# A change to a kernel

A Trainium2 kernel in raw Bass. Each change is traced through the code before it is run; then its result is given, and at the end why.

## The inputs

The reference program's inputs, by name, type and shape:

~~~text
x: float32 [16, 128, 1024]
ctx_4096: float32 [16, 128, 1024]
L0_xattn_Wq: float32 [512, 128]
L0_xattn_Wk: float32 [512, 128]
L0_xattn_Wv: float32 [512, 128]
L0_xattn_Wo: float32 [128, 512]
L0_xattn_bo: float32 [128]
L0_xattn_g: float32 [1, 128, 1]
L0_ffn_qweight: int32 [512, 1024]
L0_ffn_scales: float32 [1024, 1]
L0_ffn_zeros: float32 [1024, 1]
L0_ffn_bias: float32 [1024]
~~~

## The kernel

This version passes the check below. Parts that the changes do not touch are left out, as marked.

~~~python
from contextlib import ExitStack
import numpy as np
import concourse.bass as bass
from concourse import mybir
F32 = mybir.dt.float32
F32R = mybir.dt.float32r
F16 = mybir.dt.float16
BF16 = mybir.dt.bfloat16
I32 = mybir.dt.int32
ALU = mybir.AluOpType
ACT = mybir.ActivationFunctionType
AX_X = mybir.AxisListType.X
P = 128
BANK = 512
STEPS = 8
LN_EPS = 1e-5
NORM_FLOOR_SQ = 1e-24
# ... lines 18 to 23 stand in the diff
    NB, DIM, N = x.shape
    HID = wq.shape[0]
    DH = 64
    HEADS = HID // DH
    HC = HID // P
    TC = N // P
    HALVES = N // BANK
    OUT = qweight.shape[1]
    RC = qweight.shape[0] // P
    assert DIM == P and TC == STEPS and HC == 4 and OUT == N and 2 * RC == TC
    q_scale = DH ** -0.5
    g_scale = float(np.sqrt(DIM))
    with ExitStack() as ctx:
        def sb(name, shape, dt=F32):
            return ctx.enter_context(nc.sbuf_tensor(name, shape, dt))
        def psum(name, shape):
            return ctx.enter_context(nc.psum_tensor(name, shape, F32))
        def sem(name):
            return ctx.enter_context(nc.semaphore(name))
# ... lines 43 to 45 left out
        v_top = sb("v_top", [P, 1])
# ... lines 47 to 56 left out
        zero_bc = sb("zero_bc", [P, OUT])
        bias_bc = sb("bias_bc", [P, OUT])
        bo_col = sb("bo_col", [P, 1])
        gs_col = sb("gs_col", [P, 1])
        bogs_col = sb("bogs_col", [P, 1])
        x_in = [sb(f"x_in{s}", [P, N]) for s in range(2)]
        c_in = [sb(f"c_in{s}", [P, N]) for s in range(2)]
        x_res = sb("x_res", [P, N])
        xn = sb("xn", [P, N])
        xn_hi = [sb(f"xn_hi{s}", [P, N], F32R) for s in range(2)]
        xn_lo = [sb(f"xn_lo{s}", [P, N], F32R) for s in range(2)]
# ... lines 68 to 73 stand in the diff
        g_fit = sb("g_fit", [P, 1])
        g_undo = sb("g_undo", [P, 1])
        gs_undo = sb("gs_undo", [P, 1])
# ... lines 77 to 80 left out
        QR = 8
        q_exp = sb("q_exp", [P, QR, HID])
# ... lines 83 to 85 left out
        q_range = sb("q_range", [P, 2 * HEADS])
        k_exp = sb("k_exp", [P, 2, N])
# ... lines 88 to 94 stand in the diff
        q_lo = sb("q_lo", [P, STEPS, HC, P], F16)
        m_t = sb("m_t", [P, HID])
        g_hi = sb("g_hi", [P, HC, P], F16)
        g_lo = sb("g_lo", [P, HC, P], F16)
        og = sb("og", [P, N])
# ... lines 100 to 110 left out
        x2n = og[:].rearrange("p (t r) -> p t r", t=2)
        spare = sb("spare", [P, N])
        ident16 = sb("ident16", [P, P], BF16)
        rs_parts = sb("rs_parts", [P, 4, 32], BF16)
        rs_rest = sb("rs_rest", [P, 1])
# ... lines 116 to 132 stand in the diff
        wo_in = k_flat[:, 3 * HID:4 * HID]
        wo_t = k_flat[:, 4 * HID:5 * HID].rearrange("p (k o) -> p k o", k=HC)
        ps_q = psum("ps_q", [P, BANK])
        ps_k = psum("ps_k", [P, HALVES * BANK])
        ps_ta = psum("ps_ta", [P, BANK])
        ps_tb = psum("ps_tb", [P, BANK])
        ps_m = psum("ps_m", [P, BANK])
# ... lines 140 to 144 left out
        consts_made = sem("consts_made")
# ... lines 146 to 186 left out
        kexp_done = sem("kexp_done")
        tk_ready = sem("tk_ready")
        tk_moved = sem("tk_moved")
        tc_ready = sem("tc_ready")
        tc_moved = sem("tc_moved")
# ... lines 192 to 197 stand in the diff
        cabs_done = sem("cabs_done")
        cabs_ready = sem("cabs_ready")
        ctop_done = sem("ctop_done")
        fit_steps = sem("fit_steps")
# ... lines 202 to 225 left out
        x2hi_turned = sem("x2hi_turned")
        x2lo_turned = sem("x2lo_turned")
        x2hi_done = sem("x2hi_done")
        x2lo_done = sem("x2lo_done")
# ... lines 230 to 232 left out
        def begun(value):
            return not isinstance(value, int) or value > 0
# ... lines 235 to 252 left out
        def _(sp):
# ... lines 254 to 272 left out
            for m in range(RC):
                sp.dma_start(q_packed[m], qweight[m * P:(m + 1) * P, :]).then_inc(qw_loaded, 16)
            load_x(1, 1)
            load_c(1, 1)
            def turn_q(b, p, name):
                tok, turned, done, turned_sem = ((q_tok_hi, q_hi, qhi_done, qhi_turned) if name == "hi" else
                                                 (q_tok_lo, q_lo, qlo_done, qlo_turned))
                sp.wait_ge(done, 4 * b + p + 1)
                if b > 0:
# ... lines 282 to 302 stand in the diff
                if do_f and f < NB - 1:
                    sp.wait_ge(y_done, 2 * (f + 1))
                    sp.dma_start(out[f], y[:]).then_inc(y_stored, 16)
                elif do_f:
                    for h in range(2):
                        sp.wait_ge(y_done, 2 * f + h + 1)
                        sp.dma_start(halves(out[f])[h], halves(y)[h]).then_inc(y_stored, 16)
# ... lines 310 to 314 left out
            sp.wait_ge(y_stored, 16 * (NB + 1))
        @block.gpsimd
        def _(pool):
            nc.gpsimd.memset(ident[:], 0.0).then_inc(consts_made, 1)
            nc.gpsimd.memset(ones[:], 1.0).then_inc(consts_made, 1)
            nc.gpsimd.memset(neg_half[:], -0.5).then_inc(consts_made, 1)
            nc.gpsimd.memset(eps_col[:], LN_EPS).then_inc(consts_made, 1)
# ... lines 322 to 328 stand in the diff
            def iteration(i, s, do_n, do_a, do_c, do_f):
                n, a, c, f = i + 1, i, i - 1, i - 2
                def scale_q(b, p):
                    pair = q_exp[:, 2 * p:2 * p + 2, :].rearrange("p t (h d) -> p (t h) d", d=DH)
                    rec = q_rec[:, 2 * p:2 * p + 2, :].rearrange("p t h -> p (t h)")
                    pool.wait_ge(qrec_done, 4 * b + p + 1)
                    nc.gpsimd.tensor_tensor(rec, rec, q_range[:], ALU.mult).then_inc(qfit_done, 1)
                    pool.wait_ge(qfit_done, 4 * b + p + 1)
                    nc.gpsimd.tensor_tensor(pair, pair, rec.unsqueeze(2).to_broadcast([P, 2 * HEADS, DH]),
                                            ALU.mult).then_inc(qs_done, 1)
                def low_q(b, p):
# ... lines 340 to 342 left out
                    elif begun(16 * b):
# ... lines 344 to 349 stand in the diff
                for j in range(STEPS):
                    if j == 0 and do_f:
                        pool.wait_ge(stats2_done, f + 1)
                        if begun(f):
                            pool.wait_ge(x2n_done, f)
                        nc.gpsimd.tensor_tensor(ve2[:], mv2[:, 1:2], eps_col[:], ALU.add).then_inc(rstd2_steps, 1)
                        nc.gpsimd.tensor_tensor(nm2[:], mv2[:, 0:1], minus_col[:], ALU.mult).then_inc(rstd2_steps, 1)
                        pool.wait_ge(rstd2_steps, 4 * f + 1)
                        nc.gpsimd.tensor_tensor(rstd2[:], ve2[:], neg_half[:, 0:1], ALU.pow).then_inc(rstd2_steps, 1)
                        pool.wait_ge(rstd2_steps, 4 * f + 3)
# ... lines 360 to 367 stand in the diff
                        low_q(a, 0)
                    if j == 3 and do_n:
                        pool.wait_ge(chi_done, n + 1)
                        nc.gpsimd.tensor_tensor(c_lo[:], c_in[1 - s][:], c_hi[:].bitcast(F32),
                                                ALU.subtract).then_inc(clo_done, 1)
# ... lines 373 to 409 left out
        def _(act):
# ... lines 411 to 423 left out
            def set_up_ffn(j):
# ... lines 425 to 428 left out
                if 1 <= j < 4:
                    row = (scale_bc, zero_bc, bias_bc)[j - 1]
                    for h in range(HALVES):
                        act.wait_ge(rows_ready, 2 * (j - 1) + h + 1)
                        nc.scalar.activation(halves(row)[h], ps_o[h][:], ACT.Copy).then_inc(rows_moved, 1)
                if j > 0:
                    convert_nibble(j - 1)
            def iteration(i, s, do_n, do_a, do_c, do_f):
# ... lines 437 to 446 stand in the diff
                def high_q(b, p):
# ... lines 448 to 451 left out
                    elif begun(16 * b):
                        act.wait_ge(qhi_turned[p + 2], 16 * b)
                        act.wait_ge(qlo_done, 4 * b + p - 1)
                    nc.scalar.activation(q_tok_hi[p % 2][:], q_exp[:, 2 * p:2 * p + 2, :].rearrange("p t d -> p (t d)"),
# ... lines 456 to 474 stand in the diff
                    act.wait_ge(out_ready, 2 * c + h + 1)
# ... lines 476 to 482 stand in the diff
                        act.wait_ge(x2lo_done, f + 1)
                    nc.scalar.activation(halves(og)[h], ps_o[h][:], ACT.Identity, bias=bogs_col[:],
                                         scale=gs_undo[:]).then_inc(og_done, 1)
                if isinstance(i, int) and i == FIRST:
                    set_up()
                for j in range(STEPS):
                    if j == 4 and isinstance(i, int) and i == FIRST:
                        set_up_rest()
                    if j == 0 and do_c:
# ... lines 492 to 499 stand in the diff
                            nc.scalar.dma_start(x_res[:], x[c]).then_inc(xres_loaded, 16)
                    if j == 0 and (not isinstance(i, int) or 0 <= i < NB - 2):
# ... lines 502 to 505 left out
                        act.wait_ge(tc_ready, 2 * (i + 1))
                        nc.scalar.dma_start(c_in[s][:], ctx_in[i + 2]).then_inc(c_loaded[s], 16)
                    if j == 0 and do_f:
# ... lines 509 to 528 stand in the diff
                        nc.scalar.activation(rs_parts[:, 0:3, 0], rs2[:].to_broadcast([P, 3]), ACT.Copy).then_inc(rs_steps, 1)
                        act.wait_ge(rs_steps, 4 * f + 1)
                        nc.scalar.activation(rs_rest[:], rs_parts[:, 0, 0:1], ACT.Identity, bias=rs2[:],
                                             scale=-1.0).then_inc(rs_steps, 1)
                        act.wait_ge(rs_steps, 4 * f + 2)
                        nc.scalar.activation(rs_parts[:, 0:3, 1], rs_rest[:].to_broadcast([P, 3]),
                                             ACT.Copy).then_inc(rs_steps, 1)
# ... lines 536 to 573 stand in the diff
                        act.wait_ge(rows_mixed, 2)
                        nc.scalar.activation(ffn_rows[:], zero_bc[:], ACT.Copy).then_inc(rows_split, 1)
                    if isinstance(i, int) and i == 1 and j == 4:
                        act.wait_ge(rows_split, 2)
                        nc.scalar.activation(ffn_rows[32:64, :], bias_bc[32:64, :], ACT.Copy)
                        nc.scalar.activation(ffn_rows[64:96, :], bias_bc[64:96, :], ACT.Copy).then_inc(rows_split, 1)
# ... lines 580 to 585 left out
        def _(dve):
# ... lines 587 to 620 left out
            def set_up_late(k):
# ... lines 622 to 634 left out
                    dve.wait_ge(w_converted, k - 1)
# ... lines 636 to 641 stand in the diff
                n, a, c, f = i + 1, i, i - 1, i - 2
                def max_k(b, j):
                    dve.wait_ge(k_ready, 8 * b + 2 * j + 2)
                    if begun(4 * (b - 1) + j + 1):
                        dve.wait_ge(kexp_done, 4 * (b - 1) + j + 1)
                    nc.vector.tensor_reduce(k_nmax[:, j:j + 1], ps_k[:], op=ALU.max, axis=AX_X,
                                            negate=True).then_inc(kmax_done, 1)
                def shift_q(j):
                    heads = ps_q[:].rearrange("p (h d) -> p h d", h=HEADS)
                    dve.wait_ge(q_ready, 8 * a + j + 1)
                    nc.vector.tensor_reduce(q_nmax[:, j, :], heads, op=ALU.max, axis=AX_X,
                                            negate=True).then_inc(qmax_done, 1)
                    dve.wait_ge(qmax_done, 8 * a + j + 1)
                    if begun(4 * (a - 1) + j // 2 + 1):
                        dve.wait_ge(qlo_done, 4 * (a - 1) + j // 2 + 1)
                    nc.vector.tensor_tensor(q_exp[:, j, :].rearrange("p (h d) -> p h d", h=HEADS), heads,
                                            q_nmax[:, j, :].unsqueeze(2).to_broadcast([P, HEADS, DH]),
                                            ALU.add).then_inc(qsub_done, 1)
                def sum_q(b, p):
                    two = slice(2 * p, 2 * p + 2)
                    dve.wait_ge(qexp_done, 8 * b + 2 * p + 2)
                    nc.vector.tensor_reduce(q_sum[:, two, :], q_exp[:, two, :].rearrange("p t (h d) -> p t h d", h=HEADS),
# ... lines 664 to 684 stand in the diff
                        dve.wait_ge(y_stored, 16 * f)
                    ps_y = ps_q if h == 1 and not do_a else ps_m
                    nc.vector.tensor_tensor(halves(y)[h], ps_y[:], halves(scale_bc)[h],
                                            ALU.mult).then_inc(ymul_done, 1)
                if isinstance(i, int) and i == 0:
                    set_up_rows()
                for j in range(STEPS):
                    if j == 6 and do_f:
                        scale_y(1)
                    if j == 7 and do_c:
                        for h in range(HALVES):
                            dve.wait_ge(rb_ready, 2 * c + h + 1)
# ... lines 697 to 703 stand in the diff
                        dve.wait_ge(g_ready, c + 1)
                        if begun(2 * c):
                            dve.wait_ge(out_ready, 2 * c)
                        nc.vector.tensor_tensor(g_hi[:], ps_o[0][:].rearrange("p (c o) -> p c o", c=HC),
                                                k_rec[:].unsqueeze(2).to_broadcast([P, HC, P]),
                                                ALU.mult).then_inc(ghi_done, 1)
                        dve.wait_ge(ghi_done, c + 1)
                        for fc in range(HC):
                            nc.vector.scalar_tensor_tensor(out=g_lo[:, fc, :], in0=ps_o[0][:, fc * P:(fc + 1) * P],
# ... lines 713 to 726 stand in the diff
                        scale_y(0)
                    if j == 3 and do_n:
                        dve.wait_ge(c_loaded[1 - s], loads(n, 1 - s))
                        if begun(n):
# ... lines 731 to 735 left out
                    if j == 5 and do_n:
                        dve.wait_ge(x_loaded[1 - s], loads(n, 1 - s))
                        if begun(n):
                            dve.wait_ge(ve1_done, n)
                            dve.wait_ge(xn_done, n)
                        for h in range(HALVES):
# ... lines 742 to 748 stand in the diff
                        set_up()
                    if j == 6 and do_c:
                        dve.wait_ge(n2_ready, c + 1)
                        if begun(c):
                            dve.wait_ge(rn_done, c)
                        nc.vector.tensor_scalar(n2[:], ps_o[0][:, 0:TC], NORM_FLOOR_SQ, None,
                                                ALU.max).then_inc(n2_moved, 1)
# ... lines 756 to 761 stand in the diff
                        dve.wait_ge(rstd1_done, n + 1)
                        if begun(n):
                            dve.wait_ge(xnhi_done, n)
                            dve.wait_ge(xnlo_done, n)
                        nc.vector.tensor_scalar(xn[:], x_in[1 - s][:], mv1[:, 0:1], rstd1[:], ALU.subtract,
                                                ALU.mult).then_inc(xn_done, 1)
                    if isinstance(i, int) and i == 0:
                        set_up_late(j)
                    if isinstance(i, int) and i == 1 and j == 1:
                        set_up_mix()
# ... lines 772 to 777 stand in the diff
                    if j == 7 and do_c:
                        if begun(4 * c):
# ... lines 780 to 784 left out
                    if j == 7 and do_a:
                        dve.wait_ge(kexp_done, 4 * (a + 1))
                        nc.vector.reciprocal(k_rec[:], k_sum[:, s, :]).then_inc(krec_done, 1)
                    if j == 7 and do_c:
                        nc.vector.bn_aggr(mv2[:], stats2[:].rearrange("p a b -> p (a b)")).then_inc(stats2_done, 1)
# ... lines 790 to 796 stand in the diff
                    last = nc.tensor.transpose(ps[:, k * P:(k + 1) * P], w[:, k, :], ident[:])
            last.then_inc(wt_ready, 1)
            pe.wait_ge(wvo_loaded, 64)
            for k in range(HC):
                last = nc.tensor.transpose(ps_tb[:, k * P:(k + 1) * P], wo_in[:, k * P:(k + 1) * P], ident[:])
            last.then_inc(wt_ready, 1)
            pe.wait_ge(wlo_done, 2)
            def set_up_vo():
                pe.wait_ge(wot_moved, 1)
                for h in range(HEADS):
                    rows = slice(DH * (h % 2), DH * (h % 2) + DH)
                    last = nc.tensor.matmul(ps_o[h % 2][:, (h // 2) * P:(h // 2 + 1) * P], wv_in[rows, h // 2, :],
                                            wo_t[rows, h // 2, :], start=True, stop=True)
                last.then_inc(vo_ready, 1)
            def set_up_cols():
                pe.wait_ge(zero_steps, 4)
                for k in range(3):
                    last = nc.tensor.transpose(ps_m[:, k * TC:(k + 1) * TC], rows_in[:, k, :], ident[0:TC, 0:TC])
# ... lines 815 to 830 left out
            def iteration(i, s, do_n, do_a, do_c, do_f):
                n, a, c, f = i + 1, i, i - 1, i - 2
                def three(ps, lhs_hi, lhs_lo, rhs_hi, rhs_lo, start=True, stop=True):
                    nc.tensor.matmul(ps, lhs_lo, rhs_hi, start=start, stop=False)
                    nc.tensor.matmul(ps, lhs_hi, rhs_lo, start=False, stop=False)
                    return nc.tensor.matmul(ps, lhs_hi, rhs_hi, start=False, stop=stop)
                def project_k(b, j, parts=(0, 1)):
                    fc = slice(j * P, (j + 1) * P)
                    if j == 0:
                        pe.wait_ge(chi_done, b + 1)
                        pe.wait_ge(clo_done, b + 1)
                    if begun(4 * b + j):
                        pe.wait_ge(kexp_done, 4 * b + j)
                    for h in parts:
                        three(halves(ps_k)[h], wk_hi[:, fc], wk_lo[:, fc], halves(c_hi)[h],
                              halves(c_lo)[h]).then_inc(k_ready, 1)
                def project_q(j):
# ... lines 848 to 853 left out
                    three(ps_q[:], xn_hi[s][:, tc], xn_lo[s][:, tc], wq_hi[:], wq_lo[:]).then_inc(q_ready, 1)
                def transpose_c(h):
                    pe.wait_ge(c_loaded[1 - s], loads(n, 1 - s))
# ... lines 857 to 863 stand in the diff
                                                   c_in[1 - s][:, tok:tok + P], ident[:])
                    last.then_inc(tc_ready, 1)
                def spread_c():
                    pe.wait_ge(cabs_done, n + 1)
                    if isinstance(i, int) and i == 0:
                        pe.wait_ge(rows_moved, 6)
                    if do_c:
# ... lines 871 to 881 stand in the diff
                                                   k_exp[:, (k // 2) % 2, tok:tok + P], ident[:])
# ... lines 883 to 890 stand in the diff
                            pe.wait_ge(m_moved, c + 1)
# ... lines 892 to 898 stand in the diff
                def mix_g():
                    pe.wait_ge(m_moved, c + 1)
                    if isinstance(i, int) and i == 1:
# ... lines 902 to 905 left out
                    for h in range(HEADS):
                        rows = slice(DH * (h % 2), DH * (h % 2) + DH)
                        last = nc.tensor.matmul(ps_o[0][rows, (h // 2) * P:(h // 2 + 1) * P],
# ... lines 909 to 911 left out
                def mix_out(h):
                    if h == 0:
                        pe.wait_ge(ghi_done, c + 1)
                        pe.wait_ge(glo_done, HC * (c + 1))
                    for p in (2 * h, 2 * h + 1):
                        pe.wait_ge(qhi_turned[p], 16 * (c + 1))
                        pe.wait_ge(qlo_turned[p], 16 * (c + 1))
                    tok = slice(4 * h, 4 * h + 4)
                    ps = ps_o[h][:].rearrange("p (t r) -> p t r", t=4)
                    for fc in range(HC):
                        last = three(ps, g_hi[:, fc, :], g_lo[:, fc, :], q_hi[:, tok, fc, :], q_lo[:, tok, fc, :],
                                     start=(fc == 0), stop=(fc == HC - 1))
                    last.then_inc(out_ready, 1)
# ... lines 925 to 931 left out
                def feed_forward(h, passes):
                    ps_y = ps_q if h == 1 and not do_a else ps_m
                    for part in passes:
# ... lines 935 to 951 left out
                        if part == 1:
                            if h == 0:
                                if isinstance(i, int) and i == 2:
                                    pe.wait_ge(rows_split, 4)
                                pe.wait_ge(rs_moved, f + 1)
# ... lines 957 to 981 stand in the diff
                            pe.wait_ge(ctop_done, 1)
# ... lines 983 to 993 left out
                    if j == 6 and do_c:
                        pe.wait_ge(sq_done, 2 * (c + 1))
                        pe.wait_ge(og_done, 2 * c + 1)
                        for t in range(TC):
                            last = nc.tensor.matmul(ps_o[0][:, t:t + 1], sq[:, t * P:(t + 1) * P], ones[:],
# ... lines 999 to 1005 left out
                    if j == 7 and do_c:
                        pe.wait_ge(rn_done, c + 1)
                        pe.wait_ge(og_done, 2 * (c + 1))
                        if do_n:
                            pe.wait_ge(ctop_done, n + 1)
                        for t in range(TC):
                            last = nc.tensor.transpose(ps_o[t // 4][:, (t % 4) * P:(t % 4 + 1) * P],
# ... lines 1013 to 1026 stand in the diff
def kernel(**inputs):
    import concourse.bacc as bacc
# ... lines 1029 to 1039 left out
~~~

## The check

Each version is built for the chip and then run in the instruction-level simulator with its race detector on. The run must end, and the outputs must be finite and agree with the reference within bounds. A version can fail by a data race, a semaphore race, a deadlock, NaN or inf, wrong values, a read of memory that it has not written, or a refusal by the build. The simulator fills memory that was never written with NaN and refuses most reads of bytes that still belong to an earlier tile.

## Change 1, to the kernel above

~~~diff
--- before.py
+++ after.py
@@ -18,6 +18,9 @@
 UNIT_FLOOR = 1e-30
 G_RANGE = 2.0 ** 15
 Q_RANGE = 2.0 ** 12
+C_RANGE = 2.0 ** 12
+K_LIFT = float(np.log(2.0 ** 12))
+TURNED = 2
 PAIRS = STEPS // 2
 ROUND = 1.5 * 2.0 ** 23
 def build(nc, x, ctx_in, wq, wk, wv, wo, bo, g, qweight, scales, zeros, bias, out):
@@ -68,6 +71,12 @@
         c_hi = sb("c_hi", [P, N], F32R)
         c_lo = sb("c_lo", [P, N], F32R)
         c_t = [sb(f"c_t{s}", [P, TC, P]) for s in range(2)]
+        c_t_hi = [sb(f"c_t_hi{s}", [P, TC, P], F16) for s in range(2)]
+        c_t_lo = [sb(f"c_t_lo{s}", [P, TC, P], F16) for s in range(2)]
+        c_unit = sb("c_unit", [P, 1])
+        c_fit = sb("c_fit", [P, 1])
+        g_back = sb("g_back", [P, 1])
+        gs_back = sb("gs_back", [P, 1])
         c_abs = sb("c_abs", [P, 1])
         c_top = sb("c_top", [P, 1])
         g_unit = sb("g_unit", [P, 1])
@@ -88,7 +97,13 @@
         k_nmax = sb("k_nmax", [P, HC])
         k_sum = sb("k_sum", [P, 2, HC])
         k_rec = sb("k_rec", [P, HC])
-        k_t = sb("k_t", [P, TC, HID])
+        k_lift = sb("k_lift", [P, 1])
+        k_bias = sb("k_bias", [P, TURNED])
+        k_hi = [sb(f"k_hi{j}", [P, N], F16) for j in range(TURNED)]
+        k_lo = [sb(f"k_lo{j}", [P, N], F16) for j in range(TURNED)]
+        k_t_hi = sb("k_t_hi", [P, TC, TURNED * P], F16)
+        k_t_lo = sb("k_t_lo", [P, TC, TURNED * P], F16)
+        k_t = sb("k_t", [P, TC, HID - TURNED * P])
         q_tok_hi = [sb(f"q_tok_hi{r}", [P, 2 * HID], F16) for r in range(2)]
         q_tok_lo = [sb(f"q_tok_lo{r}", [P, 2 * HID], F16) for r in range(2)]
         q_hi = sb("q_hi", [P, STEPS, HC, P], F16)
@@ -116,17 +131,16 @@
         rs_t = sb("rs_t", [P, P], BF16)
         row_pick = sb("row_pick", [P, 2])
         ffn_rows = sb("ffn_rows", [P, OUT], BF16)
-        x2n_hi = sb("x2n_hi", [P, N], F16)
-        x2n_lo = sb("x2n_lo", [P, N], F16)
-        x2_hi = sb("x2_hi", [P, TC, P], F16)
-        x2_lo = sb("x2_lo", [P, TC, P], F16)
+        x2n_hi, x2n_lo = (spare[:].bitcast(F16)[:, h * N:(h + 1) * N] for h in range(2))
+        x2_hi, x2_lo = (zero_bc[:].bitcast(F16)[:, h * N:(h + 1) * N].rearrange("p (t c) -> p t c", t=TC)
+                        for h in range(2))
         y = sb("y", [P, OUT])
         q_packed = [t[:].bitcast(I32) for t in (og, sq, spare, x2)]
         q_nibble = [t[:].bitcast(I32) for t in (y, x_res)]
         rows_in = sb("rows_in", [TC, 3, P])
         inv_scale = sb("inv_scale", [TC, P])
         cols = sb("cols", [P, 3, TC])
-        k_flat = k_t[:].rearrange("p t h -> p (t h)")
+        k_flat = q_exp[:].rearrange("p t h -> p (t h)")
         wq_in = k_flat[:, 0:HID].rearrange("p (k c) -> p k c", k=HC)
         wk_in = k_flat[:, HID:2 * HID].rearrange("p (k c) -> p k c", k=HC)
         wv_in = k_flat[:, 2 * HID:3 * HID].rearrange("p (k c) -> p k c", k=HC)
@@ -192,6 +206,15 @@
         m_ready = sem("m_ready")
         m_moved = sem("m_moved")
         krec_done = sem("krec_done")
+        kbias_done = sem("kbias_done")
+        khi_done = sem("khi_done")
+        klo_done = sem("klo_done")
+        khi_turned = sem("khi_turned")
+        klo_turned = sem("klo_turned")
+        cfit_steps = sem("cfit_steps")
+        cthi_done = sem("cthi_done")
+        ctlo_done = sem("ctlo_done")
+        gfit_steps = sem("gfit_steps")
         vabs_done = sem("vabs_done")
         vabs_ready = sem("vabs_ready")
         vtop_done = sem("vtop_done")
@@ -282,21 +305,30 @@
                     sp.wait_ge(out_ready, 2 * (b - 1) + p // 2 + 1)
                 sp.dma_start_transpose(turned[:, 2 * p:2 * p + 2, :, :].rearrange("p t c r -> p (t c) r"),
                                        tok[p % 2][:]).then_inc(turned_sem[p], 16)
+            def turn_k(b, j):
+                for tok, turned, done, turned_sem in ((k_hi, k_t_hi, khi_done, khi_turned),
+                                                      (k_lo, k_t_lo, klo_done, klo_turned)):
+                    sp.wait_ge(done, TURNED * b + j + 1)
+                    if b > 0:
+                        sp.wait_ge(m_ready, b)
+                    sp.dma_start_transpose(turned[:, :, j * P:(j + 1) * P], tok[j][:]).then_inc(turned_sem, 16)
             def iteration(i, s, do_a, do_c, do_f):
                 a, c, f = i, i - 1, i - 2
                 if do_f:
                     sp.wait_ge(x2hi_done, f + 1)
                     if f > 0:
                         sp.wait_ge(y_ready, 2 * f)
-                    sp.dma_start_transpose(x2_hi[:], x2n_hi[:]).then_inc(x2hi_turned, 16)
+                    sp.dma_start_transpose(x2_hi, x2n_hi).then_inc(x2hi_turned, 16)
                 if do_c:
                     turn_q(c, 3, "hi")
                 if do_f:
                     sp.wait_ge(x2lo_done, f + 1)
-                    sp.dma_start_transpose(x2_lo[:], x2n_lo[:]).then_inc(x2lo_turned, 16)
+                    sp.dma_start_transpose(x2_lo, x2n_lo).then_inc(x2lo_turned, 16)
                 if do_c:
                     turn_q(c, 3, "lo")
                 if do_a:
+                    for j in range(TURNED):
+                        turn_k(a, j)
                     for p in range(2):
                         turn_q(a, p, "hi")
                         turn_q(a, p, "lo")
@@ -322,7 +354,8 @@
             nc.gpsimd.memset(minus_col[:], -1.0).then_inc(consts_made, 1)
             nc.gpsimd.memset(q_range[:], Q_RANGE).then_inc(consts_made, 1)
             nc.gpsimd.memset(rs_parts[:], 0.0).then_inc(consts_made, 1)
-            pool.wait_ge(consts_made, 7)
+            nc.gpsimd.memset(k_lift[:], K_LIFT).then_inc(consts_made, 1)
+            pool.wait_ge(consts_made, 8)
             nc.gpsimd.memset(rs_parts[:, 0:3, 3], 1.0).then_inc(consts_made, 1)
             nc.gpsimd.affine_select(out=ident[:], in_=ident[:], compare_op=ALU.not_equal, fill=1.0,
                                     base=0, pattern=[[-1, P]], channel_multiplier=1).then_inc(consts_made, 1)
@@ -344,6 +377,11 @@
                         pool.wait_ge(qlo_turned[p + 2], 16 * b)
                     nc.gpsimd.tensor_tensor(q_tok_lo[p % 2][:], q_exp[:, 2 * p:2 * p + 2, :].rearrange("p t d -> p (t d)"),
                                             q_tok_hi[p % 2][:], ALU.subtract).then_inc(qlo_done, 1)
+                def low_k(j):
+                    pool.wait_ge(khi_done, TURNED * a + j + 1)
+                    if begun(32 * a):
+                        pool.wait_ge(klo_turned, 16 * TURNED * a)
+                    nc.gpsimd.tensor_tensor(k_lo[j][:], k_exp[:, j, :], k_hi[j][:], ALU.subtract).then_inc(klo_done, 1)
                 def add_y(h):
                     pool.wait_ge(ymul_done, 2 * f + h + 1)
                     nc.gpsimd.tensor_tensor(halves(y)[h], halves(y)[h], halves(x2)[h], ALU.add).then_inc(y_done, 1)
@@ -360,8 +398,12 @@
                         nc.gpsimd.tensor_tensor(nmr2[:], nm2[:], rstd2[:], ALU.mult).then_inc(rstd2_steps, 1)
                     if j == 0 and do_c:
                         scale_q(c, 3)
+                    if j == 0 and do_a:
+                        low_k(0)
                     if j == 0 and do_c:
                         low_q(c, 3)
+                    if j == 1 and do_a:
+                        low_k(1)
                     if j == 2 and do_a:
                         scale_q(a, 0)
                     if j == 3 and do_a:
@@ -437,10 +479,26 @@
                 n, a, c, f = i + 1, i, i - 1, i - 2
                 def exp_k(b, sums, j):
                     act.wait_ge(kmax_done, 4 * b + j + 1)
-                    if begun(8 * b + 2 * (j - 2) + 2):
-                        act.wait_ge(tk_ready, 8 * b + 2 * (j - 2) + 2)
-                    nc.scalar.activation(k_exp[:, j % 2, :], ps_k[:], ACT.Exp, bias=k_nmax[:, j:j + 1],
+                    if j < TURNED:
+                        if begun(4 * (b - 1) + j + 1):
+                            act.wait_ge(kexp_done, 4 * (b - 1) + j + 1)
+                        nc.scalar.activation(k_bias[:, j:j + 1], k_nmax[:, j:j + 1], ACT.Identity,
+                                             bias=k_lift[:]).then_inc(kbias_done, 1)
+                        act.wait_ge(kbias_done, TURNED * b + j + 1)
+                        if begun(4 * (b - 1) + 2 * j + 2):
+                            act.wait_ge(tk_ready, 4 * (b - 1) + 2 * j + 2)
+                        bias = k_bias[:, j:j + 1]
+                    else:
+                        act.wait_ge(klo_done, TURNED * b + j - 1)
+                        bias = k_nmax[:, j:j + 1]
+                    nc.scalar.activation(k_exp[:, j % 2, :], ps_k[:], ACT.Exp, bias=bias,
                                          accum_out=k_sum[:, sums, j:j + 1]).then_inc(kexp_done, 1)
+                def high_k(j):
+                    act.wait_ge(kexp_done, 4 * a + j + 1)
+                    if begun(TURNED * (a - 1) + j + 1):
+                        act.wait_ge(khi_turned, 16 * TURNED * a)
+                        act.wait_ge(klo_done, TURNED * (a - 1) + j + 1)
+                    nc.scalar.activation(k_hi[j][:], k_exp[:, j, :], ACT.Copy).then_inc(khi_done, 1)
                 def exp_q(j):
                     act.wait_ge(qsub_done, 8 * a + j + 1)
                     nc.scalar.activation(q_exp[:, j, :], q_exp[:, j, :], ACT.Exp).then_inc(qexp_done, 1)
@@ -456,19 +514,22 @@
                                          ACT.Copy).then_inc(qhi_done, 1)
                 def move_tk(k):
                     t0, fc = 4 * (k % 2), k // 2
-                    act.wait_ge(tk_ready, 8 * a + k + 1)
+                    act.wait_ge(tk_ready, 4 * a + k + 1)
                     if k == 0 and begun(a):
                         act.wait_ge(m_ready, a)
                     nc.scalar.activation(k_t[:, t0:t0 + 4, fc * P:(fc + 1) * P],
                                          (ps_ta, ps_tb)[k % 2][:].rearrange("p (t c) -> p t c", t=4),
                                          ACT.Copy).then_inc(tk_moved, 1)
-                def move_tc(h):
-                    act.wait_ge(tc_ready, 2 * n + h + 1)
-                    if h == 0 and begun(n - 1):
-                        act.wait_ge(m_ready, n - 1)
-                    nc.scalar.activation(c_t[1 - s][:, 4 * h:4 * h + 4, :],
-                                         (ps_ta, ps_tb)[h][:].rearrange("p (t c) -> p t c", t=4),
-                                         ACT.Copy).then_inc(tc_moved, 1)
+                def move_tc(b, sb_, h):
+                    turned = (ps_ta, ps_tb)[h][:].rearrange("p (t c) -> p t c", t=4)
+                    act.wait_ge(tc_ready, 2 * b + h + 1)
+                    act.wait_ge(cfit_steps, 2 * (b + 1))
+                    if h == 0 and begun(b - 1):
+                        act.wait_ge(m_ready, b - 1)
+                    nc.scalar.activation(c_t_hi[sb_][:, 4 * h:4 * h + 4, :], turned, ACT.Identity,
+                                         scale=c_fit[:]).then_inc(cthi_done, 1)
+                    nc.scalar.activation(c_t[sb_][:, 4 * h:4 * h + 4, :], turned, ACT.Identity,
+                                         scale=c_fit[:]).then_inc(tc_moved, 1)
                 def squares(h):
                     if isinstance(i, int) and i == 1 and h == 0:
                         act.wait_ge(bogs_done, 1)
@@ -476,7 +537,7 @@
                     if h == 0 and begun(c):
                         act.wait_ge(n2_ready, c)
                     if h == 0:
-                        act.wait_ge(fit_steps, 5 * (c + 1))
+                        act.wait_ge(fit_steps, 2 * (c + 1))
                     nc.scalar.activation(halves(sq)[h], ps_o[h][:], ACT.Square, bias=bo_col[:],
                                          scale=g_undo[:]).then_inc(sq_done, 1)
                     if do_f and h == 0:
@@ -492,8 +553,12 @@
                         act.wait_ge(m_ready, c + 1)
                         if begun(c):
                             act.wait_ge(g_ready, c)
-                        act.wait_ge(fit_steps, 5 * c + 3)
+                        if isinstance(i, int) and i == 1:
+                            act.wait_ge(gfit_steps, 4)
                         nc.scalar.activation(m_t[:], ps_m[:], ACT.Identity, scale=g_fit[:]).then_inc(m_moved, 1)
+                    if j == 0 and do_a:
+                        move_tc(a, s, 1)
+                        high_k(0)
                     if j == 0 and do_c:
                         if begun(c):
                             act.wait_ge(x2_done, 2 * c)
@@ -509,20 +574,20 @@
                         act.wait_ge(rstd2_steps, 4 * (f + 1))
                         nc.scalar.activation(x2n, x2[:].rearrange("p (r t) -> p t r", t=2), ACT.Identity,
                                              bias=nmr2[:], scale=rstd2[:], accum_out=rs2[:]).then_inc(x2n_done, 1)
-                    if 1 <= j < 5 and do_a:
-                        move_tk(2 * (j - 1))
-                    if j in (1, 2) and do_a:
-                        move_tk(2 * (j - 1) + 1)
-                    if do_a:
-                        exp_q(j)
-                    if j == 0 and do_f:
                         act.wait_ge(x2n_done, f + 1)
                         if begun(f):
                             act.wait_ge(x2hi_turned, 16 * f)
                             act.wait_ge(x2lo_done, f)
-                        nc.scalar.activation(x2n_hi[:], og[:], ACT.Copy).then_inc(x2hi_done, 1)
+                        nc.scalar.activation(x2n_hi, og[:], ACT.Copy).then_inc(x2hi_done, 1)
+                    if j == 0 and do_a:
+                        exp_k(a, s, 1)
+                        exp_q(0)
+                        high_k(1)
                     if j == 0 and do_c:
                         high_q(c, 3)
+                    if j == 1 and do_a:
+                        exp_k(a, s, 2)
+                        exp_q(1)
                     if j == 1 and do_f:
                         if begun(f):
                             act.wait_ge(rs_ready, f)
@@ -536,38 +601,46 @@
                         act.wait_ge(rs_steps, 4 * f + 3)
                         nc.scalar.activation(rs_parts[:, 0:3, 2], rs_parts[:, 0:3, 1], ACT.Identity, bias=rs_rest[:],
                                              scale=-1.0).then_inc(rs_steps, 1)
-                    if j == 2 and do_f:
+                    if j == 2 and do_a:
+                        exp_q(2)
+                    if j == 3 and do_a:
+                        move_tk(0)
+                        exp_k(a, s, 3)
+                        move_tk(1)
+                    if j == 3 and do_f:
                         act.wait_ge(rs_ready, f + 1)
                         if begun(2 * f):
                             act.wait_ge(y_ready, 2 * f)
                         nc.scalar.activation(rs_t[:], ps_o[1][:, 0:P], ACT.Copy).then_inc(rs_moved, 1)
-                    if j < 3 and do_a:
-                        exp_k(a, s, j + 1)
-                    if j in (3, 4) and do_a:
-                        move_tk(2 * (j - 1) + 1)
                     if j == 3 and do_a:
+                        exp_q(3)
                         high_q(a, 0)
                     if j == 3 and do_n:
                         act.wait_ge(c_loaded[1 - s], loads(n, 1 - s))
                         if begun(8 * n):
                             act.wait_ge(k_ready, 8 * n)
                         nc.scalar.activation(c_hi[:], c_in[1 - s][:], ACT.Copy).then_inc(chi_done, 1)
+                    if j == 4 and do_a:
+                        move_tk(2)
+                        exp_q(4)
+                        move_tk(3)
                     if j == 4 and do_c:
                         squares(0)
                         squares(1)
                     if j == 4 and do_a:
                         high_q(a, 1)
-                    if j in (6, 7) and do_n:
-                        move_tc(j - 6)
-                    if j == 7 and do_n:
-                        exp_k(n, 1 - s, 0)
+                    if j >= 5 and do_a:
+                        exp_q(j)
                     if j == 6 and do_n:
+                        move_tc(n, 1 - s, 0)
                         act.wait_ge(xn_done, n + 1)
                         if begun(8 * a):
                             act.wait_ge(q_ready, 8 * a)
                         nc.scalar.activation(xn_hi[1 - s][:], xn[:], ACT.Copy).then_inc(xnhi_done, 1)
                     if j == 6 and do_a:
                         high_q(a, 2)
+                    if j == 7 and do_n:
+                        exp_k(n, 1 - s, 0)
                     if isinstance(i, int) and i == 0:
                         set_up_ffn(j)
                     if isinstance(i, int) and i == 1 and j == 2:
@@ -636,6 +709,14 @@
                 if k == 3:
                     dve.wait_ge(vabs_ready, 1)
                     nc.vector.tensor_reduce(v_top[:], ps_m[:, 0:P], op=ALU.max, axis=AX_X).then_inc(vtop_done, 1)
+                    dve.wait_ge(vtop_done, 1)
+                    nc.vector.tensor_scalar(g_unit[:], v_top[:], UNIT_FLOOR, C_RANGE * P / G_RANGE, ALU.max,
+                                            ALU.mult).then_inc(gfit_steps, 1)
+                    dve.wait_ge(gfit_steps, 1)
+                    nc.vector.reciprocal(g_fit[:], g_unit[:]).then_inc(gfit_steps, 1)
+                    nc.vector.tensor_scalar(g_back[:], g_unit[:], q_scale / Q_RANGE, None, ALU.mult).then_inc(gfit_steps, 1)
+                    dve.wait_ge(gfit_steps, 3)
+                    nc.vector.tensor_scalar(gs_back[:], g_back[:], gs_col[:], None, ALU.mult).then_inc(gfit_steps, 1)
                 nc.vector.tensor_scalar(q_nibble[k % 2], q_packed[k % RC], 4 * (k // RC), 15, ALU.logical_shift_right,
                                         ALU.bitwise_and).then_inc(nibble_done, 1)
             def iteration(i, s, do_n, do_a, do_c, do_f):
@@ -664,21 +745,29 @@
                                             op=ALU.add, axis=AX_X).then_inc(qsum_done, 1)
                     dve.wait_ge(qsum_done, 4 * b + p + 1)
                     nc.vector.reciprocal(q_rec[:, two, :], q_sum[:, two, :]).then_inc(qrec_done, 1)
-                def fit_g():
+                def fit_c():
+                    if begun(2 * n):
+                        dve.wait_ge(fit_steps, 2 * n)
+                        dve.wait_ge(ctlo_done, 2 * n)
+                        dve.wait_ge(tc_moved, 2 * n)
+                    nc.vector.tensor_scalar(c_unit[:], c_top[:], UNIT_FLOOR, 1.0 / C_RANGE, ALU.max,
+                                            ALU.mult).then_inc(cfit_steps, 1)
+                    dve.wait_ge(cfit_steps, 2 * n + 1)
+                    nc.vector.reciprocal(c_fit[:], c_unit[:]).then_inc(cfit_steps, 1)
+                def low_tc(b, sb_, h):
+                    dve.wait_ge(cthi_done, 2 * b + h + 1)
+                    nc.vector.scalar_tensor_tensor(out=c_t_lo[sb_][:, 4 * h:4 * h + 4, :].rearrange("p t c -> p (t c)"),
+                                                   in0=(ps_ta, ps_tb)[h][:], scalar=c_fit[:],
+                                                   in1=c_t_hi[sb_][:, 4 * h:4 * h + 4, :].rearrange("p t c -> p (t c)"),
+                                                   op0=ALU.mult, op1=ALU.subtract).then_inc(ctlo_done, 1)
+                def undo_g():
                     if isinstance(i, int) and i == 0:
-                        dve.wait_ge(vtop_done, 1)
-                    dve.wait_ge(ctop_done, a + 1)
-                    nc.vector.tensor_scalar(g_unit[:], c_top[:], v_top[:], P / G_RANGE, ALU.mult,
-                                            ALU.mult).then_inc(fit_steps, 1)
-                    dve.wait_ge(fit_steps, 5 * a + 1)
-                    nc.vector.tensor_scalar(g_unit[:], g_unit[:], UNIT_FLOOR, None, ALU.max).then_inc(fit_steps, 1)
-                    dve.wait_ge(fit_steps, 5 * a + 2)
-                    nc.vector.reciprocal(g_fit[:], g_unit[:]).then_inc(fit_steps, 1)
+                        dve.wait_ge(gfit_steps, 4)
+                    dve.wait_ge(cfit_steps, 2 * a + 1)
                     if do_c:
                         dve.wait_ge(og_done, 2 * (c + 1))
-                    nc.vector.tensor_scalar(g_undo[:], g_unit[:], q_scale / Q_RANGE, None, ALU.mult).then_inc(fit_steps, 1)
-                    dve.wait_ge(fit_steps, 5 * a + 4)
-                    nc.vector.tensor_tensor(gs_undo[:], g_undo[:], gs_col[:], ALU.mult).then_inc(fit_steps, 1)
+                    nc.vector.tensor_scalar(g_undo[:], c_unit[:], g_back[:], None, ALU.mult).then_inc(fit_steps, 1)
+                    nc.vector.tensor_scalar(gs_undo[:], c_unit[:], gs_back[:], None, ALU.mult).then_inc(fit_steps, 1)
                 def scale_y(h):
                     dve.wait_ge(y_ready, 2 * f + h + 1)
                     if h == 0 and begun(16 * f):
@@ -697,7 +786,7 @@
                             dve.wait_ge(og_done, 2 * c + h + 1)
                             nc.vector.tensor_tensor(halves(og)[h], halves(og)[h], ps_o[h][:],
                                                     ALU.mult).then_inc(att_done, 1)
-                    if do_a:
+                    if do_a and j > 0:
                         shift_q(j)
                     if j == 0 and do_c:
                         dve.wait_ge(krec_done, c + 1)
@@ -713,14 +802,17 @@
                                                            scalar=k_rec[:, fc:fc + 1], in1=g_hi[:, fc, :],
                                                            op0=ALU.mult, op1=ALU.subtract).then_inc(glo_done, 1)
                     if j < 3 and do_a:
-                        if j == 2:
-                            sum_q(a, 0)
                         max_k(a, j + 1)
-                    if j == 0 and do_f:
+                    if j == 0 and do_a:
+                        shift_q(0)
+                        low_tc(a, s, 1)
+                    if j == 2 and do_a:
+                        sum_q(a, 0)
+                    if j == 1 and do_f:
                         dve.wait_ge(x2hi_done, f + 1)
                         if begun(f):
                             dve.wait_ge(x2lo_turned, 16 * f)
-                        nc.vector.tensor_tensor(x2n_lo[:], og[:], x2n_hi[:], ALU.subtract).then_inc(x2lo_done, 1)
+                        nc.vector.tensor_tensor(x2n_lo, og[:], x2n_hi, ALU.subtract).then_inc(x2lo_done, 1)
                     if j == 3 and do_f:
                         if isinstance(i, int) and i == 2:
                             dve.wait_ge(rows_moved, 6)
@@ -742,7 +834,7 @@
                             nc.vector.bn_stats(stats1[:, h, :], halves(x_in[1 - s])[h]).then_inc(stats1_part, 1)
                         dve.wait_ge(stats1_part, 2 * (n + 1))
                     if j == 5 and do_a:
-                        fit_g()
+                        undo_g()
                     if j == 5 and do_n:
                         nc.vector.bn_aggr(mv1[:], stats1[:].rearrange("p a b -> p (a b)")).then_inc(stats1_done, 1)
                     if j == 5 and isinstance(i, int) and i == FIRST:
@@ -756,6 +848,8 @@
                     if j == 6 and do_n:
                         dve.wait_ge(cabs_ready, n + 1)
                         nc.vector.tensor_reduce(c_top[:], ps_o[1][:, 0:P], op=ALU.max, axis=AX_X).then_inc(ctop_done, 1)
+                        dve.wait_ge(ctop_done, n + 1)
+                        fit_c()
                     if j == 6 and do_a:
                         sum_q(a, 2)
                     if j == 6 and do_n:
@@ -772,6 +866,7 @@
                     if isinstance(i, int) and i == 1 and j in (3, 5):
                         set_up_split((j - 3) // 2)
                     if j == 7 and do_n:
+                        low_tc(n, 1 - s, 0)
                         max_k(n, 0)
                     if j == 7 and do_a:
                         sum_q(a, 3)
@@ -790,7 +885,7 @@
             pipeline(dve, iteration)
         @block.tensor
         def _(pe):
-            pe.wait_ge(consts_made, 9)
+            pe.wait_ge(consts_made, 10)
             pe.wait_ge(wqk_loaded, 32)
             for w, ps in ((wk_in, ps_ta), (wq_in, ps_q)):
                 for k in range(HC):
@@ -857,7 +952,7 @@
                     if isinstance(i, int) and i == FIRST:
                         pe.wait_ge(wot_moved, 1)
                     else:
-                        pe.wait_ge(tk_moved, 8 * n + h - 1)
+                        pe.wait_ge(tk_moved, 4 * n + h - 1)
                     for t in range(4):
                         tok = (4 * h + t) * P
                         last = nc.tensor.transpose((ps_ta, ps_tb)[h][:, t * P:(t + 1) * P],
@@ -871,11 +966,12 @@
                         pe.wait_ge(og_done, 2 * (c + 1))
                     nc.tensor.transpose(ps_o[1][:, 0:P], c_abs[:].to_broadcast([P, P]), ident[:]).then_inc(cabs_ready, 1)
                 def transpose_k(k):
-                    pe.wait_ge(kexp_done, 4 * a + k // 2 + 1)
+                    pe.wait_ge(kexp_done, 4 * a + TURNED + k // 2 + 1)
                     if k < 2:
                         pe.wait_ge(tc_moved, 2 * a + k + 1)
+                        pe.wait_ge(ctlo_done, 2 * a + k + 1)
                     else:
-                        pe.wait_ge(tk_moved, 8 * a + k - 1)
+                        pe.wait_ge(tk_moved, 4 * a + k - 1)
                     for t in range(4):
                         tok = (4 * (k % 2) + t) * P
                         last = nc.tensor.transpose((ps_ta, ps_tb)[k % 2][:, t * P:(t + 1) * P],
@@ -883,8 +979,11 @@
                     last.then_inc(tk_ready, 1)
                 def mix_m(t0, t1):
                     if t0 == 0:
-                        pe.wait_ge(tk_moved, 8 * (a + 1))
+                        pe.wait_ge(khi_turned, 16 * TURNED * (a + 1))
+                        pe.wait_ge(klo_turned, 16 * TURNED * (a + 1))
+                        pe.wait_ge(tk_moved, 4 * (a + 1))
                         pe.wait_ge(tc_moved, 2 * (a + 1))
+                        pe.wait_ge(ctlo_done, 2 * (a + 1))
                         if isinstance(i, int) and i == 0:
                             pe.wait_ge(vtop_done, 1)
                         if do_c:
@@ -892,7 +991,9 @@
                         if do_f:
                             pe.wait_ge(ymul_done, 2 * (f + 1))
                     for t in range(t0, t1):
-                        last = nc.tensor.matmul(ps_m[:], c_t[s][:, t, :], k_t[:, t, :], start=(t == 0),
+                        three(ps_m[:, 0:TURNED * P], c_t_hi[s][:, t, :], c_t_lo[s][:, t, :], k_t_hi[:, t, :],
+                              k_t_lo[:, t, :], start=(t == 0), stop=(t == TC - 1))
+                        last = nc.tensor.matmul(ps_m[:, TURNED * P:], c_t[s][:, t, :], k_t[:, t, :], start=(t == 0),
                                                 stop=(t == TC - 1))
                     if t1 == TC:
                         last.then_inc(m_ready, 1)
@@ -957,25 +1058,21 @@
                             nc.tensor.matmul(ps_y[:], rs_t[:], halves(ffn_rows)[h], start=False,
                                              stop=True).then_inc(y_ready, 1)
                 for j in range(STEPS):
-                    if 1 <= j < 5 and do_a:
-                        transpose_k(2 * (j - 1))
+                    if j in (3, 4) and do_a:
+                        transpose_k(2 * (j - 3))
+                    if j == 1 and do_c:
+                        mix_out(0)
                     if do_a:
                         project_q(j)
-                    if 1 <= j < 5 and do_a:
-                        transpose_k(2 * (j - 1) + 1)
-                    if j == 0 and do_a:
-                        project_k(a, 1, (0,))
+                    if j in (3, 4) and do_a:
+                        transpose_k(2 * (j - 3) + 1)
                     if j == 0 and do_c:
                         mix_g()
-                    if j == 0 and do_a:
-                        project_k(a, 1, (1,))
-                    if j == 1 and do_c:
-                        mix_out(0)
                     if j in (2, 3) and do_f:
-                        if j == 2:
+                        if j == 3:
                             spread_rs()
                         feed_forward(0, (j - 2,))
-                    if 1 <= j < 3 and do_a:
+                    if j < 3 and do_a:
                         project_k(a, j + 1)
                     if isinstance(i, int) and i == 0:
                         if j == 0:
@@ -1013,14 +1110,14 @@
                                                        rn[:, t:t + 1].to_broadcast([P, P]), ident[:])
                             if t % 4 == 3:
                                 last.then_inc(rb_ready, 1)
-                    if j == 7 and do_n:
-                        transpose_c(1)
                     if j == 7 and do_a:
                         mix_m(4, 5)
                     if j == 7 and do_n:
                         project_k(n, 0)
                     if j == 7 and do_a:
                         mix_m(5, TC)
+                    if j == 7 and do_n:
+                        transpose_c(1)
             pipeline(pe, iteration)
 _INS = ["x", "ctx_4096", "L0_xattn_Wq", "L0_xattn_Wk", "L0_xattn_Wv", "L0_xattn_Wo", "L0_xattn_bo", "L0_xattn_g",
         "L0_ffn_qweight", "L0_ffn_scales", "L0_ffn_zeros", "L0_ffn_bias"]
~~~

### Trace

1. Hunks in order.
- Constants C_RANGE, K_LIFT, TURNED=2.
- New SBUF: `c_t_hi/lo`, `c_unit`, `c_fit`, `g_back`, `gs_back`, `k_lift`, `k_bias`, `k_hi/lo`, `k_t_hi/lo`. `k_t` is halved.
- `x2n_hi/lo` now alias `spare`, `x2_hi/lo` alias `zero_bc`, `k_flat` aliases `q_exp`.
- Nine new semaphores.
- SP: `turn_k`, two transposes each for j=0,1.
- Pool: `k_lift` memset (counts 7→8, 9→10), `low_k`.
- ACT: lifted `exp_k`, `high_k`, `move_tk` 8→4 per batch, two-read `move_tc`, reordered j blocks.
- DVE: `gfit`, `fit_c`, `low_tc`, `undo_g`, later `x2n_lo`.
- PE: `transpose_k` at j=3,4 only; `mix_m` split over two column halves of `ps_m`; moved `mix_out(0)`, `spread_rs`, `transpose_c(1)`.

2. Alias `k_flat` on `q_exp`. Both hold 8·512 = 4096 fp32, so the size fits. Slots 0 and 1 hold wq and wk, slot 2 wv, slot 3 wo, slot 4 `wo_t`. Could `shift_q(0)` at i=0 overwrite wq early? It waits `q_ready` 1, and PE's transposes of `wq_in` precede `project_q(0)`; matmuls complete in program order. The readers in `set_up_vo` need slots 2 and 4, overwritten after `q_ready` 3 and 5. The call's place is in lines left out, so that part is not checked further.

3. Alias `x2_hi/lo` on `zero_bc`: 1024 fp32 = 2048 fp16, two halves of N=1024. The visible ACT reader of `zero_bc` is at i=1. The first transpose waits `x2hi_done` 1, made by ACT at i=2 after `x2n_done`, which needs `rstd2_steps` 4, which needs `stats2_done` 1 from DVE at i=1, j=7. That follows `set_up_split` at j=3 and 5 on DVE's FIFO. `spare` as `q_packed[2]` is consumed in i=0's `set_up_late`, also earlier on DVE. Both aliases are ordered by that chain.

4. `consts_made`: eight memsets, then `rs_parts[:, 0:3, 3]` and the ident select, giving 10. PE waits 10. ACT first reads `k_lift` in `exp_k(0, ., 0)` after `kmax_done`, hence after `k_ready`, hence after PE's wait. That closes for `k_lift`.

5. k path, batch a. `high_k(0)` waits `kexp_done` 4a+1. `low_k(0)` waits `khi_done` 2a+1. `turn_k(a,0)` waits both halves. Can a `khi_turned` wait be met by the wrong DMA? At a=1, `high_k(1)` waits 32 while the j=0 transpose of a=1 may be running. However `high_k(0)` already waited for 32 on the same engine before `khi_done` 3 let that transpose start. The same holds for `low_k`. For a=0, the `begun` arguments are -1 and 0, so both are skipped. `exp_k` j=2 reuses k_exp slot 0 after `klo_done` 2b+1, j=3 slot 1 after 2b+2. The next batch's j=0 waits `tk_ready` 4(b-1)+2, the transposes of fc 2. These counts agree.

6. Deadlock walk, middle trip. ACT j=0 does `move_tc(a,s,1)`, `high_k(0)`, `exp_k(1)`, `exp_q(0)`, `high_k(1)`, `high_q(c,3)`. `exp_k(1)` needs `kmax_done` 4a+2, from DVE after g_hi/g_lo, from PE `mix_g`, from `m_moved`, which ACT gave earlier in j=0. SP's order x2hi, q3 hi, x2lo, q3 lo, k: x2lo waits DVE at j=1 after `max_k(a,2)`, needing `project_k(a,2)`, needing `mix_out(0)`, which uses only q pairs 0 and 1 of c. No cycle. At j=3, `transpose_k(0)` needs `kexp_done` 4a+3 from ACT at j=1; `exp_k(3)` needs `klo_done` 2a+2 from Pool at j=1. `transpose_c(1)` at j=7 waits `tk_moved` 4n, which ACT reaches at j=4. `fit_c` waits `fit_steps` 2n (DVE j=5), `ctlo_done` 2n and `tc_moved` 2n (both j=0). No cycle in the printed lines. The place of `mix_out(1)` relative to the moved `spread_rs` is left out.

7. Scales. `c_t` carries 4096/c_top. `g_unit` is v_top·C_RANGE·P/G_RANGE. `undo_g` multiplies `c_unit` by `g_back`, giving back both. The 2^12 lift in `k_exp` is also in `k_sum`, so `k_rec` removes it. At i=0, `gs_back` needs `gs_col` by j=3; its writer is left out.

8. `move_tc` against `low_tc`. ACT reads the bank twice: the first read does `.then_inc(cthi_done, 1)`, the second fills `c_t`. DVE's `low_tc` waits only `cthi_done` 2b+h+1 and reads the same bank. Does anything order DVE's read with ACT's second read? `tc_moved` is not waited there, so nothing does. The Trainium skill's PSUM page says ScalarE and VectorE reads of one bank and quadrant at once collide, reads against reads included. On silicon this is a hazard. Neither access writes the bank, so whether a race detector reports it is open; overlap also depends on timing. It remains a possible fault.

9. `mix_m`, the shared bank. `ps_m` is `[P, BANK]` fp32, 512·4 = 2048 bytes, exactly one bank. Per t: `three(ps_m[:, 0:TURNED * P], ..., start=(t == 0)...)`, then `nc.tensor.matmul(ps_m[:, TURNED * P:], ..., start=(t == 0)...)`. Do two open groups disturb each other?
- t=0: the first matmul of `three` starts, clears the bank's bits and sets columns 0-255; two more add. Then the `k_t` matmul with start=True on columns 256-511 clears the bits of the whole bank, columns 0-255 included, and sets 256-511.
- t=1: the first matmul of `three` has start=False, finds bits clear on columns 0-255 and overwrites. The t=0 sum there is gone. The next two add.
- t=2 to 7: bits are set, everything accumulates. Columns 256-511 are complete.
The Trainium skill's PSUM page states exactly this: a second `first_mm` in one bank clears the first group's bits, and the first group's next matmul overwrites its partial sum, with no error. The old code had a single group over the full bank.

10. Consequence followed. Columns 0-255 of `ps_m`, fc 0 and 1, heads 0-3, lack the first 128 tokens in every batch. `k_sum` still counts all 1024 tokens. So `m_t`, then `g_hi/g_lo` for those heads, are short by one eighth of the context. Numbers remain finite. `squares`, the norm and the feed-forward carry the error into `out`.

11. Remaining operands. `low_tc` has one PSUM input, one fp16 SBUF input and a [P,1] scalar: legal. `low_k` on Pool touches only SBUF. The k transposes are 2-byte, 128 partitions, into a destination with 512-byte steps, within the 32-byte alignment rule. Net growth is about 8 KiB, and the full total cannot be formed.

12. Weighing. By the PSUM page, the lost t=0 partial sum is certain on the chip on every schedule and affects every batch. The unordered ACT/DVE reads of `ps_ta` and `ps_tb` are a second, possible fault of the read-against-read kind. No deadlock or uninitialised read is shown. The forecast is a run that ends finite with outputs off from the reference.

Verdict before the run: it gives wrong values (chance of passing: 15 in 100).

### Result

The version failed with a data race.

~~~text
PsumBankConflict: PSUM bank conflict (core 0): DVE READ(ps_ta) and the earlier Activation READ(ps_ta) both use PSUM bank 3, partitions 0-31, and nothing orders them: the earlier instruction is Activation instruction #7 and engine DVE is only synchronized with Activation instructions through #6.
Prior Instruction I-1233 : ACT Activation out=[dt.float32@c_t0_set:[[1024, 128], [1, 512]]] in=[dt.float32@ps_ta_set:[[512, 128], [1, 512]], 0, dt.float32@c_fit_set:[[1, 128], [1, 1]], 0] func=ActivationFunctionType.Identity  update:S[tc_moved]++1
Current Instruction I-2361 : DVE TensorScalarPtr wait:S[cthi_done]>=1 out=[dt.float16@c_t_lo0_set:[[1024, 128], [1, 512]]] in=[dt.float32@ps_ta_set:[[512, 128], [1, 512]], dt.float32@c_fit_set:[[1, 128], [1, 1]], dt.float16@c_t_hi0_set:[[1024, 128], [1, 512]]] op0=AluOpType.mult reverse0=False op1=AluOpType.subtract reverse1=False apply_transpose=False is_tensor_scalar_addr=False is_scalar_tensor_tensor=True is_tensor_tensor_scan=False negate_second_output=False  update:S[ctlo_done]++1
~~~

## Trying a fix

Step 8 found it: `low_tc` (I-2361) awaits only `cthi_done`, Activation #6, while I-1233, #7, still reads `ps_ta`. `low_tc` must await that copy's `tc_moved`, for both banks. Step 9's separate fault is also mended: `mix_m` may clear the `ps_m` bits only once.

~~~diff
--- before.py
+++ after.py
@@ -757,4 +757,5 @@
                 def low_tc(b, sb_, h):
                     dve.wait_ge(cthi_done, 2 * b + h + 1)
+                    dve.wait_ge(tc_moved, 2 * b + h + 1)
                     nc.vector.scalar_tensor_tensor(out=c_t_lo[sb_][:, 4 * h:4 * h + 4, :].rearrange("p t c -> p (t c)"),
                                                    in0=(ps_ta, ps_tb)[h][:], scalar=c_fit[:],
@@ -994,5 +995,5 @@
                         three(ps_m[:, 0:TURNED * P], c_t_hi[s][:, t, :], c_t_lo[s][:, t, :], k_t_hi[:, t, :],
                               k_t_lo[:, t, :], start=(t == 0), stop=(t == TC - 1))
-                        last = nc.tensor.matmul(ps_m[:, TURNED * P:], c_t[s][:, t, :], k_t[:, t, :], start=(t == 0),
+                        last = nc.tensor.matmul(ps_m[:, TURNED * P:], c_t[s][:, t, :], k_t[:, t, :], start=False,
                                                 stop=(t == TC - 1))
                     if t1 == TC:
~~~

`tc_moved` reaches 2b+h+1 at the second ACT read, which never waits for that `low_tc`, so the reads are ordered without a cycle. In `mix_m`, the first matmul of `three` clears the bank; the `k_t` matmul then overwrites columns 256-511 at t=0 and leaves the other bits set. No space is added. The main risk is a further fault in left-out setup, such as the `q_exp` alias or the `gs_col` writer. Chance of passing: 66 in 100.

The patched version stopped with an error in the simulator.

~~~text
RuntimeError: I-3536: start=False matmul into ps_m outside an open accumulation group in that PSUM bank (none started, already stopped, or the data belongs to another group): missing start=True?
~~~

### A second try, on top of the first

The bank conflict is gone: `low_tc` now follows both ACT reads. The second edit of the first try fell short. Setting `start=False` on the `k_t` matmul kept the bits, but left columns 256-511 of `ps_m` without a group of their own. I-3536 is a `start=False` matmul outside an open group; the message does not give t. At t=0 only columns 0-255 have been started; at t=7 `three` has already stopped before the `k_t` matmul. Restoring `start=(t == 0)` in place would clear the first group's bits between t=0 and t=1 again. The two groups must follow one another: all eight steps of `three`, through `stop`, then all eight `k_t` matmuls with their own start and stop. The call with `t1 == TC` is the place, as `m_ready` hangs there.

~~~diff
--- before.py
+++ after.py
@@ -995,7 +995,8 @@
                         three(ps_m[:, 0:TURNED * P], c_t_hi[s][:, t, :], c_t_lo[s][:, t, :], k_t_hi[:, t, :],
                               k_t_lo[:, t, :], start=(t == 0), stop=(t == TC - 1))
-                        last = nc.tensor.matmul(ps_m[:, TURNED * P:], c_t[s][:, t, :], k_t[:, t, :], start=False,
-                                                stop=(t == TC - 1))
                     if t1 == TC:
+                        for t in range(TC):
+                            last = nc.tensor.matmul(ps_m[:, TURNED * P:], c_t[s][:, t, :], k_t[:, t, :],
+                                                    start=(t == 0), stop=(t == TC - 1))
                         last.then_inc(m_ready, 1)
                 def mix_g():
~~~

The second group's start clears bits only after the first group has stopped, and its data stay for `m_t`. Each group has one start and one stop. The waits at `t0 == 0` cover the later reads of `c_t` and `k_t`, and `m_ready` still follows every matmul. The risk is that a left-out `mix_m` call breaks the order 0 to TC, or that a left-out line hides a third fault. Chance of passing: 76 in 100.

The patched version passed the check.

The run confirms the ordered reads and the sequential `ps_m` groups together; it tests neither hunk alone, and no chip was used. The patch cures the race. `mix_m` gives up its per-t interleaving of `k_t` matmuls. "The two groups must follow one another" is too strict: on the chip the one clear at the start of `three` lets the `k_t` matmul overwrite its own columns at t=0 and add from t=1 on. The message asks for an open group in the bank. At t=0 `three` holds one open, so t=7, after its `stop`, fits, but the message does not settle t. "`mix_m` may clear the `ps_m` bits only once" is false: the passing version clears them twice, the second time after `three` has ended.

## Why change 1 failed

The Trainium skill's PSUM page bars two engines from one bank and quadrant at once, reads included; on a chip, overlap means `PSUM_COLLISION` and mostly wrong data. ScalarE's strict FIFO makes `tc_moved` cover both reads. Before the change only ScalarE read the turned c out of `ps_ta` and `ps_tb`. For `ps_m`, that page says a second `first_mm` clears the open group's bits; the simulator also refuses `start=False` after the group's `stop`.

The trace in hindsight. Step 8 found the pair and then went wrong: "whether a race detector reports it is open". A detector judges ordering, and step 8 had already shown that none exists. The PSUM page cited there counts reads against reads, and the check lists its race detector, so the printed code sufficed.

Step 12 then ranked the pair as only "possible", below the lost sum, and its forecast of a run that ends finite was false. Order of meeting also pointed the other way: `low_tc(n, 1 - s, 0)` runs for batch 0 before that batch's `mix_m`, which waits `ctlo_done`.

Step 9's arithmetic recounts correctly under the PSUM page. No run shows that lost sum: the race stopped the first run, and the first try had already altered the start. The patched version does not have it, because the `k_t` group starts only after `three` has run all eight steps.

To carry over. When a change gives a second engine a read of a PSUM bank that another engine reads more than once, check that each of those reads is ordered before or after its own, for example by a wait on the last of them. Treat reads of one bank and quadrant by two engines, with nothing to order them, as a fault, since reads that overlap collide too. When a change splits one accumulation group into two in a bank, check where each starts and stops.
